# A change to a kernel

A Trainium2 kernel in Tile. Each change is traced through the code before it is run; then its result is given, and at the end why.

## The inputs

From the reference program:

~~~python
kernel_name = 'mk_conv_attn_hybrid_d2_conv_nchw256_a6ef21'
~~~

The reference program's inputs, by name, type and shape:

~~~text
x: float32 [4, 256, 64, 64]
L0_conv_Wq: float32 [256, 256]
L0_conv_bq: float32 [256]
L0_conv_Wk: float32 [256, 256]
L0_conv_bk: float32 [256]
L0_conv_Wv: float32 [256, 256]
L0_conv_bv: float32 [256]
L0_conv_Wo: float32 [256, 256]
L0_conv_bo: float32 [256]
L1_attn_Wp: float32 [128, 256]
L1_attn_bp: float32 [128]
L1_attn_Wg: float32 [1, 128]
L1_ffn_router_w: float32 [8, 256]
L1_ffn_w1: float32 [8, 256, 256]
L1_ffn_b1: float32 [8, 256]
L1_ffn_w2: float32 [8, 256, 256]
L1_ffn_b2: float32 [8, 256]
~~~

## The kernel

This version passes the check below.

~~~python
from contextlib import ExitStack
import concourse.bass as bass
import concourse.tile as tile
from concourse import mybir
from concourse.masks import make_identity
from concourse._compat import with_exitstack
FP = mybir.dt.float32
AF = mybir.ActivationFunctionType
ALU = mybir.AluOpType
AX = mybir.AxisListType
PSUM = bass.MemoryType.PSUM
P = 128
NEG = -1.0e30
def steps(*gens):
    for g in gens:
        yield from g
@with_exitstack
def hybrid_block_kernel(ctx: ExitStack, tc: tile.TileContext, ins: dict, out: bass.AP):
    nc = tc.nc
    x = ins["x"]
    B, C, HW = x.shape
    W = 64
    NC = C // P
    TB = 512
    NT = TB // P
    NBI = HW // TB
    NB = B * NBI
    E = ins["w1b"].shape[0]
    WIN = 64
    GRP = C // 32
    SCALE = float(C) ** -0.5
    EPS = 1e-5
    XBUFS = 3
    TBUFS = 4
    XW = TB + 2 * W
    AHEAD = NBI
    FETCH = 2
    I32, U32 = mybir.dt.int32, mybir.dt.uint32
    ENG = mybir.EngineType
    GROUPS = (*[2] * 13, *[1] * 6)
    assert sum(GROUPS) == NB
    first_of = [sum(GROUPS[:k]) for k in range(len(GROUPS))]
    where = [(k, j) for k, n in enumerate(GROUPS) for j in range(n)]
    U = 2
    UP = U * P
    slots_of = [2 * n * TB // UP for n in GROUPS]
    slots_of[0] -= E - 1
    slots_of[-1] += 2 * (E - 1)
    assert slots_of[0] > 0
    first_slot = [sum(slots_of[:k]) for k in range(len(GROUPS) + 1)]
    SLOTS = max(slots_of)
    N = B * HW
    ROOM = N + UP
    RW = C + 2 * E
    IN_RANGE = "a slot's expert and row are computed on the chip from counts of a known sum"
    const = ctx.enter_context(tc.tile_pool(name="const", bufs=1))
    xsp = ctx.enter_context(tc.tile_pool(name="xsp", bufs=3))
    xp = ctx.enter_context(tc.tile_pool(name="xp", bufs=XBUFS))
    xtp = ctx.enter_context(tc.tile_pool(name="xtp", bufs=TBUFS))
    vp = ctx.enter_context(tc.tile_pool(name="vp", bufs=3))
    w1p = ctx.enter_context(tc.tile_pool(name="w1p", bufs=1))
    w2p = ctx.enter_context(tc.tile_pool(name="w2p", bufs=2))
    w3p = ctx.enter_context(tc.tile_pool(name="w3p", bufs=3))
    w4p = ctx.enter_context(tc.tile_pool(name="w4p", bufs=4))
    rowp = ctx.enter_context(tc.tile_pool(name="rowp", bufs=7))
    w1sp = ctx.enter_context(tc.tile_pool(name="w1sp", bufs=3))
    hbm = ctx.enter_context(tc.tile_pool(name="hbm", bufs=1, space=bass.MemoryType.DRAM))
    ps_a = ctx.enter_context(tc.tile_pool(name="ps_a", bufs=5, space=PSUM))
    ps_s = ctx.enter_context(tc.tile_pool(name="ps_s", bufs=3, space=PSUM))
    xt, xT = {}, {}
    def load_x(g):
        if g >= NB:
            return
        b, i = divmod(g, NBI)
        t = xp.tile([P, NC, XW], FP, tag="x", name=f"x_{g}")
        lo, hi = max(0, i * TB - W), min(HW, i * TB + TB + W)
        at = lo - (i * TB - W)
        nc.sync.dma_start(
            t[:, :, at : at + hi - lo], x[b, :, lo:hi].rearrange("(c p) n -> p c n", p=P)
        )
        xt[g] = t
    def load_xT(g):
        if g >= NB:
            return
        b, i = divmod(g, NBI)
        t = xtp.tile([P, NT, C], FP, tag="xT", name=f"xT_{g}")
        nc.sync.dma_start(
            t, ins["xT"][b, i * TB : (i + 1) * TB, :].rearrange("(t p) c -> p t c", p=P)
        )
        xT[g] = t
    xs_of, stats = {}, {}
    def load_xs(g):
        if g >= NB:
            return
        b, i = divmod(g, NBI)
        pool, tag = (xtp, "xT") if g < NBI and g % 3 else (xsp, "xs")
        t = pool.tile([P, NC, TB], FP, tag=tag, name=f"xs_{g}")
        nc.sync.dma_start(
            t, x[b, :, i * TB : (i + 1) * TB].rearrange("(c p) n -> p c n", p=P)
        )
        xs_of[g] = t
    def channel_stats(g):
        if g >= NB:
            return
        b, i = divmod(g, NBI)
        t = xs_of.pop(g)
        if i == 0:
            stats[b] = w2p.tile([P, NC, NBI, 6], FP, tag="stats", name=f"stats_{b}")
        for c in range(NC):
            inst = nc.vector.bn_stats(stats[b][:, c, i, :], t[:, c, :])
            if b:
                tc.keep_in_program_order(inst)
    for g in range(NBI):
        load_xs(g)
        channel_stats(g)
    for g in range(XBUFS):
        load_x(g)
    def load_const(name, shape, src):
        t = const.tile(shape, FP, tag=name, name=name)
        nc.scalar.dma_start(t, src)
        return t
    def proj_w(*names):
        t = w2p.tile([P, len(names), NC, C], FP, tag="xc", name=names[0])
        for n, name in enumerate(names):
            nc.scalar.dma_start(t[:, n], ins[name].rearrange("(c p) o -> p c o", p=P))
        return (t[:, n] for n in range(len(names)))
    wqT, wkT = proj_w("WqT", "WkT")
    wvT, wo = proj_w("WvT", "Wo")
    bq, bk, bv = (load_const(n, [P, NC], ins[n]) for n in ("bq", "bk", "bv"))
    outb = const.tile([P, C], FP, tag="outb", name="outb")
    nc.scalar.dma_start(outb, ins["bo"].partition_broadcast(P))
    A = ins["WpT"].shape[1]
    wpr = const.tile([P, NC, A + E], FP, tag="wpr", name="wpr")
    nc.scalar.dma_start(wpr[:, :, 0:A], ins["WpT"].rearrange("(c p) a -> p c a", p=P))
    nc.scalar.dma_start(wpr[:, :, A:], ins["rwT"].rearrange("(c p) e -> p c e", p=P))
    bp = load_const("bp", [P, A], ins["bp"].partition_broadcast(P))
    wg = load_const("wg", [P, A], ins["wg"].partition_broadcast(P))
    F1 = NC * C
    w1b = const.tile([P, E, F1 + NC], FP, tag="w1b", name="w1b")
    w2 = const.tile([P, E, NC, C], FP, tag="w2", name="w2")
    b2b = const.tile([P, E, C], FP, tag="b2b", name="b2b")
    def load_experts():
        nc.sync.dma_start(w1b, ins["w1b"].rearrange("e p n -> p e n"))
        for e in range(E):
            nc.sync.dma_start(w2[:, e], ins["w2"][e].rearrange("(c p) f -> p c f", p=P))
        nc.sync.dma_start(b2b, ins["b2"].partition_broadcast(P))
    ident = const.tile([P, P], FP, tag="ident", name="ident")
    make_identity(nc, ident)
    nhalf = const.tile([P, 4], FP, tag="nhalf", name="nhalf")
    nc.gpsimd.memset(nhalf, -0.5)
    gavg = const.tile([P, P], FP, tag="gavg", name="gavg")
    nc.gpsimd.memset(gavg, 1.0 / GRP)
    gview = gavg.rearrange("p (j k) -> p j k", k=GRP)
    nc.gpsimd.affine_select(
        out=gview, in_=gview, compare_op=ALU.is_ge, fill=0.0,
        base=0, pattern=[[-GRP, P // GRP], [0, GRP]], channel_multiplier=1,
    )
    nc.gpsimd.affine_select(
        out=gview, in_=gview, compare_op=ALU.is_ge, fill=0.0,
        base=GRP - 1, pattern=[[GRP, P // GRP], [0, GRP]], channel_multiplier=-1,
    )
    NK = 4 * W
    mask = const.tile([P, NK], FP, tag="mask", name="mask")
    nc.gpsimd.memset(mask, NEG)
    pads = const.tile([P, 3], FP, tag="pads", name="pads")
    nc.gpsimd.memset(pads, NEG)
    for r in range(2):
        part = mask[r * W : (r + 1) * W]
        near = part[:, r * W : (r + 3) * W].rearrange("p (a w) -> p a w", w=W)
        nc.gpsimd.memset(near, 0.0)
        for sign in (1, -1):
            nc.gpsimd.affine_select(
                out=near, in_=near, compare_op=ALU.is_ge, fill=NEG,
                base=1, pattern=[[0, 3], [-sign, W]], channel_multiplier=sign,
            )
        for edge in (0, W - 1):
            nc.gpsimd.affine_select(
                out=pads[r * W : (r + 1) * W], in_=pads[r * W : (r + 1) * W],
                compare_op=ALU.not_equal, fill=0.0,
                base=-edge, pattern=[[0, 3]], channel_multiplier=1,
            )
    logits = []
    for n in range(4):
        t = const.tile([P, NK + 3], FP, tag=f"logits_{n}", name=f"logits_{n}")
        nc.gpsimd.tensor_copy(t[:, NK:], pads)
        logits.append(t)
    band = const.tile([P, P], FP, tag="band", name="band")
    nc.gpsimd.memset(band, 1.0)
    nc.gpsimd.affine_select(
        out=band, in_=band, compare_op=ALU.is_ge, fill=0.0,
        base=0, pattern=[[1, P]], channel_multiplier=-1,
    )
    nc.gpsimd.affine_select(
        out=band, in_=band, compare_op=ALU.is_ge, fill=0.0,
        base=WIN - 1, pattern=[[-1, P]], channel_multiplier=1,
    )
    bandl = const.tile([P, WIN], FP, tag="bandl", name="bandl")
    nc.gpsimd.memset(bandl, 1.0)
    nc.gpsimd.affine_select(
        out=bandl[0:WIN], in_=bandl[0:WIN], compare_op=ALU.is_ge, fill=0.0,
        base=0, pattern=[[1, WIN]], channel_multiplier=-1,
    )
    nc.gpsimd.affine_select(
        out=bandl[WIN:P], in_=bandl[WIN:P], compare_op=ALU.is_ge, fill=0.0,
        base=-1, pattern=[[-1, WIN]], channel_multiplier=1,
    )
    before_ = const.tile([P, P], FP, tag="before", name="before")
    nc.gpsimd.memset(before_, 1.0)
    nc.gpsimd.affine_select(
        out=before_, in_=before_, compare_op=ALU.is_gt, fill=0.0,
        base=0, pattern=[[1, P]], channel_multiplier=-1,
    )
    ones = const.tile([P, P], FP, tag="ones", name="ones")
    nc.gpsimd.memset(ones, 1.0)
    def iota(name, shape, pattern, base=0, by_partition=0):
        t = const.tile(shape, FP, tag=name, name=name)
        nc.gpsimd.iota(
            t, pattern=pattern, base=base, channel_multiplier=by_partition,
            allow_small_or_imprecise_dtypes=True,
        )
        return t
    favour = iota("favour", [P, NT, E], [[0, NT], [-1, E]], base=E)
    region = iota("region", [P, E], [[ROOM, E]])
    place = iota("place", [P, NT], [[P, NT]], by_partition=1)
    upto = const.tile([1, E, E], FP, tag="upto", name="upto")
    nc.gpsimd.memset(upto, 1.0)
    nc.gpsimd.affine_select(
        out=upto, in_=upto, compare_op=ALU.is_ge, fill=0.0,
        base=0, pattern=[[1, E], [-1, E]], channel_multiplier=0,
    )
    slot_no = iota("slot_no", [1, SLOTS], [[1, SLOTS]])
    slot_row = iota("slot_row", [1, SLOTS], [[UP, SLOTS]])
    given = const.tile([1, E], FP, tag="given", name="given")
    nc.gpsimd.memset(given, 0.0)
    base = const.tile([1, E + 1], FP, tag="base", name="base")
    nc.gpsimd.memset(base, float(E * ROOM))
    blank = const.tile([P, U, RW], FP, tag="blank", name="blank")
    nc.gpsimd.memset(blank, 0.0)
    nc.vector.tensor_scalar_add(
        blank[:, :, C + E :].bitcast(U32), place[:, 0:U].unsqueeze(2).to_broadcast([P, U, E]),
        float(N),
    )
    rows_in = hbm.tile([E * ROOM + UP, RW], FP, tag="rows_in", name="rows_in")
    def rows_at(at):
        return rows_in[bass.ds(at, UP), :].rearrange("(t p) r -> p t r", p=P)
    nc.sync.dma_start(rows_at(E * ROOM), blank)
    stored = [
        nc.sync.dma_start(
            out[N:, :].rearrange("(t p) c -> p t c", p=P), blank[:, :, 0:C]
        ).ins
    ]
    def rsqrt(out_, var, eps, n, name):
        ve = w4p.tile([P, 4], FP, tag="ve", name=f"ve_{name}")
        nc.vector.tensor_scalar_add(ve[:, :n], var, eps)
        nc.gpsimd.tensor_tensor(out_, ve[:, :n], nhalf[:, :n], ALU.pow)
    def rsqrt_v(out_, var, eps, n, name):
        def four(tag, dtype=FP):
            return w4p.tile([P, 4], dtype, tag=tag, name=f"{tag}_{name}")[:, :n]
        ve, guess, t = four("nve"), four("guess", I32), four("nt")
        nc.vector.tensor_scalar_add(ve, var, eps)
        nc.vector.tensor_single_scalar(guess, ve.bitcast(I32), 1, op=ALU.arith_shift_right)
        nc.vector.tensor_scalar(guess, guess, -1.0, float(0x5F3759DF), ALU.mult, ALU.add)
        y = guess.bitcast(FP)
        for last in (False, False, True):
            nc.vector.tensor_mul(t, y, y)
            nc.vector.scalar_tensor_tensor(t, t, -0.5, ve, ALU.mult, ALU.mult)
            new = out_ if last else y
            nc.vector.scalar_tensor_tensor(new, t, 1.5, y, ALU.add, ALU.mult)
    qk = const.tile([P, NC, C], FP, tag="qk", name="qk")
    qb = const.tile([P, NC], FP, tag="qb", name="qb")
    vo = const.tile([P, NC, C + 1], FP, tag="vo", name="vo")
    qbk = const.tile([P, 1], FP, tag="qbk", name="qbk")
    bqb = w3p.tile([P, 2, NC, P], FP, tag="xl_tok", name="bqb")
    for ci in range(NC):
        nc.gpsimd.tensor_copy(bqb[:, 0, ci, :], bq[:, ci : ci + 1].to_broadcast([P, P]))
        nc.gpsimd.tensor_copy(bqb[:, 1, ci, :], bv[:, ci : ci + 1].to_broadcast([P, P]))
    def product(dst, pairs, n, name):
        ps = ps_a.tile([P, n], FP, tag="a", name=f"pw_{name}")
        for k, (lhsT, rhs) in enumerate(pairs):
            nc.tensor.matmul(ps, lhsT, rhs, start=(k == 0), stop=(k == NC - 1))
        return ps
    for c in range(NC):
        cols = slice(c * P, (c + 1) * P)
        both = range(NC)
        ps = product(qk, [(wqT[:, o, cols], wkT[:, o, :]) for o in both], C, f"qk{c}")
        nc.scalar.mul(qk[:, c, :], ps, SCALE)
        ps = product(qb, [(wkT[:, o, cols], bq[:, o : o + 1]) for o in both], 1, f"qb{c}")
        nc.scalar.mul(qb[:, c : c + 1], ps, SCALE)
        ps = product(vo, [(wvT[:, o, cols], wo[:, o, :]) for o in both], C, f"vo{c}")
        nc.scalar.copy(vo[:, c, 0:C], ps)
        ps = product(vo, [(wqT[:, o, cols], bk[:, o : o + 1]) for o in both], 1, f"u{c}")
        nc.scalar.mul(vo[:, c, C : C + 1], ps, SCALE)
    ps = product(qbk, [(bqb[:, 0, o, :], bk[:, o : o + 1]) for o in range(NC)], 1, "qbk")
    nc.scalar.mul(qbk, ps, SCALE)
    ps = product(outb, [(bqb[:, 1, o, :], wo[:, o, :]) for o in range(NC)], C, "outb")
    nc.vector.tensor_add(outb, outb, ps)
    mean_c = const.tile([P, P], FP, tag="mean_c", name="mean_c")
    nc.gpsimd.memset(mean_c, 1.0 / C)
    ps = product(wpr, [(mean_c, wpr[:, ci, :]) for ci in range(NC)], A + E, "wpr")
    for ci in range(NC):
        nc.vector.tensor_sub(wpr[:, ci, :], wpr[:, ci, :], ps)
    norm = {}
    def image_norm(b):
        mv = w2p.tile([P, NC, 2], FP, tag="imv", name=f"imv_{b}")
        for c in range(NC):
            nc.vector.bn_aggr(mv[:, c, :], stats[b][:, c].rearrange("p i s -> p (i s)"))
        mean = w2p.tile([P, NC], FP, tag="imean", name=f"imean_{b}")
        nc.vector.tensor_copy(mean, mv[:, :, 0])
        gm = ps_a.tile([P, NC], FP, tag="a", name=f"gm_{b}")
        nc.tensor.matmul(gm, gavg, mean, start=True, stop=True)
        spread = w2p.tile([P, NC], FP, tag="ispread", name=f"ispread_{b}")
        nc.vector.tensor_sub(spread, mean, gm)
        nc.vector.tensor_mul(spread, spread, spread)
        nc.vector.tensor_add(spread, spread, mv[:, :, 1])
        gv = ps_a.tile([P, NC], FP, tag="a", name=f"gv_{b}")
        nc.tensor.matmul(gv, gavg, spread, start=True, stop=True)
        vc = w2p.tile([P, NC], FP, tag="ivc", name=f"ivc_{b}")
        nc.vector.scalar_tensor_tensor(vc, gv, EPS, mv[:, :, 1], ALU.mult, ALU.add)
        rc = w2p.tile([P, NC], FP, tag="irc", name=f"irc_{b}")
        rsqrt_v(rc, vc, EPS * EPS, NC, f"c{b}")
        norm[b] = (mean, rc)
    xn, vt, v0, qt, ct = {}, {}, {}, {}, {}
    def produce(g):
        if g >= NB:
            return
        b, i = divmod(g, NBI)
        if i == 0:
            image_norm(b)
        mean, rc = norm[b]
        t = xn[g] = xt.pop(g)
        lo = W if i == 0 else 0
        hi = XW - W if i == NBI - 1 else XW
        for c in range(NC):
            tc.keep_in_program_order(nc.vector.tensor_scalar(
                t[:, c, lo:hi], t[:, c, lo:hi], mean[:, c : c + 1], rc[:, c : c + 1],
                ALU.subtract, ALU.mult,
            ))
        if lo:
            nc.gpsimd.memset(t[:, :, 0:lo], 0.0)
        if hi < XW:
            nc.gpsimd.memset(t[:, :, hi:XW], 0.0)
        yield
        v = vp.tile([P, NT, C + 1], FP, tag="v", name=f"v_{g}")
        vt[g] = v
        if i == 0:
            v0[b] = w1p.tile([P, C + 1], FP, tag="v0", name=f"v0_{b}")
        for j in range(0 if i == 0 else 1, NT + 1):
            ps = ps_a.tile([P, C + 1], FP, tag="a", name=f"psv_{g}_{j}")
            for ci in range(NC):
                nc.tensor.matmul(
                    ps, t[:, ci, j * P : (j + 1) * P], vo[:, ci, :],
                    start=(ci == 0), stop=(ci == NC - 1),
                )
            nc.scalar.copy(v[:, j - 1, :] if j else v0[b], ps)
            if j == 2:
                yield
        yield
        first = v0[b] if i == 0 else vt[g - 1][:, NT - 1, :]
        qdotb = w2p.tile([P, NT], FP, tag="qdotb", name=f"qdotb_{g}")
        ct[g] = qdotb
        H = P // 2
        nc.scalar.activation(
            qdotb[0:H, 0:1], first[H:P, C : C + 1], AF.Identity, bias=qbk[H:P]
        )
        nc.scalar.activation(
            qdotb[0:H, 1:NT], v[H:P, 0 : NT - 1, C], AF.Identity, bias=qbk[H:P]
        )
        nc.scalar.activation(qdotb[H:P, :], v[0:H, :, C], AF.Identity, bias=qbk[0:H])
        q = w2p.tile([P, NC, TB], FP, tag="q", name=f"q_{g}")
        qt[g] = q
        for co in range(NC):
            ps = ps_a.tile([P, TB], FP, tag="a", name=f"psq_{g}_{co}")
            for ci in range(NC):
                nc.tensor.matmul(
                    ps, qk[:, ci, co * P : (co + 1) * P], t[:, ci, W : W + TB],
                    start=(ci == 0), stop=(ci == NC - 1),
                )
            nc.scalar.activation(q[:, co, :], ps, AF.Identity, bias=qb[:, co : co + 1])
            if co == NC - 1:
                tc.keep_in_program_order(nc.vector.tensor_add(
                    xT[g], xT[g], outb.unsqueeze(1).to_broadcast([P, NT, C])
                ))
            yield
    def token_norm(srcs, name, rsqrt=rsqrt):
        mv = w2p.tile([P, NT, 2], FP, tag="tmv", name=f"tmv_{name}")
        for t, src in enumerate(srcs):
            st = w4p.tile([P, 6], FP, tag="tst", name=f"tst_{name}_{t}")
            nc.vector.bn_stats(st, src)
            nc.vector.bn_aggr(mv[:, t, :], st)
        rstd = w2p.tile([P, NT], FP, tag="trstd", name=f"trstd_{name}")
        rsqrt(rstd, mv[:, :, 1], 1e-5, NT, name)
        return mv, rstd
    wxs, sums, table, norm1 = {}, {}, {}, {}
    hots, chosens, tokens = {}, {}, {}
    dispatched = {k: [] for k in range(len(GROUPS))}
    latest = []
    def paced(inst):
        if latest:
            tc.add_manual_dep(
                inst.ins, latest[-1].name,
                mybir.DependencyInfo(mybir.DependencyClass.Sync, mybir.DependencyReason.DATA),
                reason="pace of the indirect transfers",
            )
        return inst
    def attend(g):
        if g >= NB:
            return
        b, i = divmod(g, NBI)
        t_, v, q, x1T = xn.pop(g), vt[g], qt.pop(g), xT[g]
        first = v0[b] if i == 0 else vt[g - 1][:, NT - 1, :]
        def softmax(pair):
            top = w4p.tile([P, 2], FP, tag="stop", name=f"stop_{g}_{pair}")
            rows = []
            for u in range(2):
                t = pair + u
                ps = ps_a.tile([P, NK], FP, tag="a", name=f"pss_{g}_{t}")
                for ci in range(NC):
                    nc.tensor.matmul(
                        ps, q[:, ci, t * P : (t + 1) * P], t_[:, ci, t * P : t * P + NK],
                        start=(ci == 0), stop=(ci == NC - 1),
                    )
                s = logits[t]
                nc.vector.tensor_tensor_reduce(
                    out=s[:, 0:NK], in0=ps, in1=mask, scale=1.0, scalar=pads[:, 0:1],
                    op0=ALU.add, op1=ALU.max, accum_out=top[:, u : u + 1],
                )
                rows.append(s)
            qdotb = ct[g][:, pair : pair + 2]
            nc.vector.tensor_add(top, top, qdotb)
            nc.vector.tensor_sub(top, qdotb, top)
            pe = w2p.tile([P, 2, NK + 3], FP, tag="pe", name=f"pe_{g}_{pair}")
            den = w4p.tile([P, 2], FP, tag="den", name=f"den_{g}_{pair}")
            for u in range(2):
                nc.scalar.activation(
                    pe[:, u, :], rows[u], AF.Exp, bias=top[:, u : u + 1],
                    accum_out=den[:, u : u + 1],
                )
            nc.vector.reciprocal(den, den)
            return pe, den
        def apply(pair, pe, den):
            pt = ps_a.tile([P, 2, 2, P], FP, tag="a", name=f"ptp_{g}_{pair}")
            for u in range(2):
                for j in range(2):
                    nc.tensor.transpose(pt[:, u, j, :], pe[:, u, j * P : (j + 1) * P], ident)
            pT = w2p.tile([P, 2, 2, P], FP, tag="pT", name=f"pT_{g}_{pair}")
            latest.append(nc.scalar.copy(pT, pt).ins)
            yield
            ps = ps_a.tile([P, 2, C], FP, tag="a", name=f"psc_{g}_{pair}")
            for u in range(2):
                t = pair + u
                vals = (v[:, t - 1, 0:C] if t else first[:, 0:C], v[:, t, 0:C])
                for j in range(2):
                    nc.tensor.matmul(
                        ps[:, u, :], pT[:, u, j, :], vals[j], start=(j == 0), stop=(j == 1)
                    )
            for u in range(2):
                nc.vector.scalar_tensor_tensor(
                    x1T[:, pair + u, :], ps[:, u, :], den[:, u : u + 1], x1T[:, pair + u, :],
                    ALU.mult, ALU.add,
                )
            yield
        got = [softmax(0)]
        yield
        got.append(softmax(2))
        yield
        yield from apply(0, *got[0])
        yield from apply(2, *got[1])
        load_x(g + XBUFS)
        norm1[g] = token_norm([x1T[:, t, :] for t in range(NT)], f"a{g}")
    def tail(g):
        if not 0 <= g < NB:
            return
        b, i = divmod(g, NBI)
        x1T = xT.pop(g)
        xc = w2p.tile([P, NC, TB], FP, tag="xc", name=f"xc_{g}")
        for c in range(NC):
            pt = ps_a.tile([P, TB], FP, tag="a", name=f"ptx_{g}_{c}")
            for t in range(NT):
                nc.tensor.transpose(
                    pt[:, t * P : (t + 1) * P], x1T[:, t, c * P : (c + 1) * P], ident
                )
            nc.scalar.copy(xc[:, c, :], pt)
        yield
        mv, rstd = norm1.pop(g)
        pj = w2p.tile([P, NT, A], FP, tag="pj", name=f"pj_{g}")
        y8 = w2p.tile([P, NT, E], FP, tag="y8", name=f"y8_{g}")
        for pair in range(0, NT, 2):
            ps = ps_a.tile([P, 2, A + E], FP, tag="a", name=f"psp_{g}_{pair}")
            for u in range(2):
                t = pair + u
                for ci in range(NC):
                    nc.tensor.matmul(
                        ps[:, u, :], xc[:, ci, t * P : (t + 1) * P], wpr[:, ci, :],
                        start=(ci == 0), stop=(ci == NC - 1),
                    )
            for u in range(2):
                t = pair + u
                nc.vector.scalar_tensor_tensor(
                    pj[:, t, :], ps[:, u, 0:A], rstd[:, t : t + 1], bp, ALU.mult, ALU.add
                )
            nc.vector.tensor_copy(y8[:, pair : pair + 2, :], ps[:, :, A:])
            yield
        nc.scalar.activation(pj, pj, AF.Tanh)
        nc.vector.tensor_mul(pj, pj, wg.unsqueeze(1).to_broadcast([P, NT, A]))
        z = w2p.tile([P, NT], FP, tag="z", name=f"z_{g}")
        nc.vector.tensor_reduce(z, pj, AX.X, ALU.add)
        yield
        nc.scalar.activation(z, z, AF.Exp, scale=-1.0)
        yield
        wx = w2p.tile([P, NT, C + 1 + E], FP, tag="wx", name=f"wx_{g}")
        wxs[g] = wx
        nc.vector.tensor_scalar_add(z, z, 1.0)
        nc.vector.reciprocal(wx[:, :, C], z)
        gr = w2p.tile([P, NT], FP, tag="gr", name=f"gr_{g}")
        nc.vector.tensor_mul(gr, wx[:, :, C], rstd)
        for t in range(NT):
            nc.vector.tensor_scalar(
                wx[:, t, 0:C], x1T[:, t, :], mv[:, t, 0:1], gr[:, t : t + 1],
                ALU.subtract, ALU.mult,
            )
        nc.vector.tensor_mul(
            wx[:, :, C + 1 :], y8, gr.unsqueeze(2).to_broadcast([P, NT, E])
        )
        yield
        wl = w1p.tile([P, NT, C + 1 + E], FP, tag="wl", name=f"wl_{g}")
        if i == 0:
            nc.vector.memset(wl[WIN:P, 0, :], 0.0)
        else:
            nc.scalar.copy(wl[WIN:P, 0, :], wxs[g - 1][WIN:P, NT - 1, :])
        nc.scalar.copy(wl[WIN:P, 1:NT, :], wx[WIN:P, 0 : NT - 1, :])
        nc.scalar.copy(wl[0:WIN], wx[0:WIN])
        yield
        t2 = x1T
        lg = w2p.tile([P, NT, E], FP, tag="lg", name=f"lg_{g}")
        for t in range(NT):
            ps = ps_a.tile([P, C + 1 + E], FP, tag="a", name=f"psw_{g}_{t}")
            nc.tensor.matmul(ps[0:WIN], bandl, wl[:, t, :], start=True, stop=True)
            nc.tensor.matmul(ps[WIN:P], band[:, WIN:P], wx[:, t, :], start=True, stop=True)
            rden = w4p.tile([P, 1], FP, tag="rden", name=f"rden_{g}_{t}")
            nc.vector.reciprocal(rden, ps[:, C : C + 1])
            nc.vector.scalar_tensor_tensor(
                t2[:, t, :], ps[:, 0:C], rden, x1T[:, t, :], ALU.mult, ALU.add
            )
            nc.vector.scalar_tensor_tensor(
                lg[:, t, :], ps[:, C + 1 :], rden, y8[:, t, :], ALU.mult, ALU.add
            )
            if t == 1:
                yield
        mv, rstd = token_norm([t2[:, t, :] for t in range(NT)], f"f{g}", rsqrt_v)
        tok = w3p.tile([P, NT, RW], FP, tag="xl_tok", name=f"tok_{g}")
        for t in range(NT):
            nc.vector.tensor_scalar(
                tok[:, t, 0:C], t2[:, t, :], mv[:, t, 0:1], rstd[:, t : t + 1],
                ALU.subtract, ALU.mult,
            )
        scale = w2p.tile([P, 2, NT], FP, tag="scale", name=f"scale_{g}")
        nc.vector.tensor_scalar_add(scale[:, 0, :], rstd, 1.0)
        nc.vector.scalar_tensor_tensor(
            scale[:, 1, :], mv[:, :, 0], -1.0, rstd, ALU.mult, ALU.mult
        )
        for t in range(NT):
            nc.scalar.activation(
                t2[:, t, :], t2[:, t, :], AF.Identity,
                scale=scale[:, 0, t : t + 1], bias=scale[:, 1, t : t + 1],
            )
        inst = nc.sync.dma_start(
            out[g * TB : (g + 1) * TB, :].rearrange("(t p) c -> p t c", p=P), t2
        ).ins
        tc.declare_no_dep(inst, group="adds", reason="sums of other blocks' rows")
        tc.add_to_no_dep_group("stores", inst)
        stored.append(inst)
        load_xT(g + TBUFS)
        yield
        all_e = [P, NT, E]
        hot = hots[g] = w2p.tile([P, 2, NT, E], FP, tag="hot", name=f"hot_{g}")
        comb = w2p.tile([P, 2, NT], FP, tag="comb", name=f"comb_{g}")
        best = w2p.tile([P, 2, NT], FP, tag="best", name=f"best_{g}")
        for c in range(2):
            nc.vector.tensor_reduce(best[:, c, :], lg, AX.X, ALU.max)
            at = w2p.tile(all_e, FP, tag="at", name=f"at_{g}_{c}")
            nc.vector.tensor_tensor(
                at, lg, best[:, c, :].unsqueeze(2).to_broadcast(all_e), ALU.is_ge
            )
            nc.vector.tensor_mul(at, at, favour)
            first = w2p.tile([P, NT], FP, tag="first", name=f"first_{g}_{c}")
            nc.vector.tensor_reduce(first, at, AX.X, ALU.max)
            nc.vector.tensor_tensor(
                hot[:, c], at, first.unsqueeze(2).to_broadcast(all_e), ALU.is_equal
            )
            if c == 0:
                nc.vector.scalar_tensor_tensor(lg, hot[:, 0], NEG, lg, ALU.mult, ALU.add)
        diff = w2p.tile([P, NT], FP, tag="diff", name=f"diff_{g}")
        nc.vector.tensor_sub(diff, best[:, 0, :], best[:, 1, :])
        nc.vector.tensor_mul(diff, diff, rstd)
        nc.scalar.activation(diff, diff, AF.Tanh, scale=0.5)
        nc.vector.tensor_scalar(comb[:, 0, :], diff, 0.5, 0.5, ALU.mult, ALU.add)
        nc.vector.tensor_scalar(comb[:, 1, :], diff, -0.5, 0.5, ALU.mult, ALU.add)
        chosen = w2p.tile([P, NT, E], FP, tag="chosen", name=f"chosen_{g}")
        nc.vector.tensor_add(chosen, hot[:, 0], hot[:, 1])
        weight = w2p.tile([P, 2, NT, E], FP, tag="weight", name=f"weight_{g}")
        nc.vector.tensor_mul(
            weight, hot, comb.unsqueeze(3).to_broadcast([P, 2, NT, E])
        )
        nc.vector.tensor_add(tok[:, :, C : C + E], weight[:, 0], weight[:, 1])
        nc.vector.tensor_scalar_add(
            tok[:, :, C + E :].bitcast(U32), place.unsqueeze(2).to_broadcast([P, NT, E]),
            float(g * TB),
        )
        chosens[g] = chosen
        tokens[g] = tok
        yield
    def ranks(g):
        if not 0 <= g < NB:
            return
        k, j = where[g]
        n_blocks = GROUPS[k]
        hot = hots.pop(g)
        chosen, tok = chosens.pop(g), tokens.pop(g)
        yield
        yield
        psk = ps_a.tile([P, 2, NT, E], FP, tag="a", name=f"psk2_{g}")
        flat = chosen.rearrange("p t e -> p (t e)")
        nc.tensor.matmul(
            psk[:, 0].rearrange("p t e -> p (t e)"), before_, flat, start=True, stop=True
        )
        nc.tensor.matmul(
            psk[:, 1].rearrange("p t e -> p (t e)"), ones, flat, start=True, stop=True
        )
        so_far = w2p.tile([P, NT + 1, E], FP, tag="so_far", name=f"so_far_{g}")
        nc.vector.tensor_copy(so_far[:, 0, :], region if g == 0 else sums[g - 1][:, NT, :])
        for t in range(NT):
            nc.vector.tensor_add(so_far[:, t + 1, :], so_far[:, t, :], psk[:, 1, t, :])
        sums[g] = so_far
        row = w2p.tile([P, NT, E], FP, tag="row", name=f"row_{g}")
        nc.vector.tensor_add(row, psk[:, 0], so_far[:, 0:NT, :])
        own = w2p.tile([P, 2, NT, E], FP, tag="own", name=f"own_{g}")
        nc.vector.tensor_mul(own, hot, row.unsqueeze(1).to_broadcast([P, 2, NT, E]))
        rowf = w2p.tile([P, 2, NT], FP, tag="rowf", name=f"rowf_{g}")
        nc.vector.tensor_reduce(rowf, own, AX.X, ALU.add)
        rows = w3p.tile([P, 2, NT], U32, tag="rows", name=f"rows_{g}")
        nc.vector.tensor_copy(rows, rowf)
        yield
        def dispatch(inst):
            for i in range(k + 1):
                tc.declare_no_dep(
                    inst, group=f"dispatch_{i}", reason="no two tokens have one row"
                )
            tc.declare_no_dep(inst, group="fetch", reason="fetched rows are not written again")
            tc.add_to_no_dep_group(f"dispatch_{k}", inst)
            dispatched[k].append(inst)
            return inst
        def give(t, c):
            return nc.gpsimd.indirect_dma_start(
                out=rows_in[:, :],
                out_offset=bass.IndirectOffsetOnAxis(ap=rows[:, c, t : t + 1], axis=0),
                in_=tok[:, t, :], in_offset=None,
            )
        for t in range(NT):
            for c in range(2):
                if not first_of[3] <= g < NB - 2:
                    give_rows(0, k)
                    dispatch(paced(give(t, c)).ins)
                else:
                    waiting.append((k, lambda t=t, c=c: in_turn(
                        dispatch(give(t, c).ins), adds[-1:], given_rows
                    )))
            yield
        if j < n_blocks - 1:
            return
        n_slots, final = slots_of[k], g == NB - 1
        if final:
            pad = w2p.tile([1, E], I32, tag="pad", name=f"pad_{k}")
            nc.vector.tensor_copy(pad, so_far[0:1, NT, :])
            for e in range(E):
                at = nc.values_load(
                    pad[0:1, e : e + 1], engines=[ENG.SP], min_val=0, max_val=E * ROOM - UP,
                    skip_runtime_bounds_check_because=IN_RANGE,
                )
                dispatch(nc.sync.dma_start(rows_at(at), blank).ins)
            yield
        def small(name, shape=(1, E), dtype=FP):
            return w1p.tile(list(shape), dtype, tag=name, name=f"{name}_{k}")
        full = small("full", dtype=I32)
        nc.vector.scalar_tensor_tensor(
            full, so_far[0:1, NT, :], float(UP - 1) if final else 0.0, region[0:1],
            ALU.add, ALU.subtract,
        )
        nc.vector.tensor_single_scalar(full, full, UP.bit_length() - 1, op=ALU.arith_shift_right)
        slots, ends, end, start = small("slots"), small("ends", (1, E, E)), small("end"), small("start")
        nc.vector.tensor_copy(slots, full)
        nc.vector.tensor_sub(slots, slots, given)
        nc.vector.tensor_mul(ends, upto, slots.unsqueeze(1).to_broadcast([1, E, E]))
        nc.vector.tensor_reduce(end, ends, AX.X, ALU.add)
        nc.vector.tensor_sub(start, end, slots)
        step = small("step")
        nc.vector.tensor_sub(base[:, 0:E], given, start)
        nc.vector.scalar_tensor_tensor(
            base[:, 0:E], base[:, 0:E], float(UP), region[0:1], ALU.mult, ALU.add
        )
        nc.vector.tensor_sub(step, base[:, 1:], base[:, 0:E])
        yield
        nc.vector.tensor_scalar(start, start, -1.0, float(n_slots), ALU.mult, ALU.add)
        nc.vector.scalar_tensor_tensor(start, start, 0.0, slots, ALU.max, ALU.min)
        nc.vector.tensor_add(given, given, start)
        by_e = [1, n_slots, E]
        past = w1p.tile([1, SLOTS, E], FP, tag="past", name=f"past_{k}")[:, 0:n_slots]
        nc.vector.tensor_tensor(
            past, slot_no[:, 0:n_slots].unsqueeze(2).to_broadcast(by_e),
            end.unsqueeze(1).to_broadcast(by_e), ALU.is_ge,
        )
        which = small("which", (1, SLOTS))[:, 0:n_slots]
        nc.vector.tensor_reduce(which, past, AX.X, ALU.add)
        tab = table[k] = w3p.tile([1, 2, SLOTS], I32, tag="tab", name=f"tab_{k}")
        nc.vector.tensor_scalar_min(tab[:, 0, 0:n_slots], which, float(E - 1))
        yield
        nc.vector.tensor_mul(past, past, step.unsqueeze(1).to_broadcast(by_e))
        first_row = small("first_row", (1, SLOTS))[:, 0:n_slots]
        nc.vector.tensor_reduce(first_row, past, AX.X, ALU.add)
        nc.vector.scalar_tensor_tensor(
            first_row, first_row, base[:, 0:1], slot_row[:, 0:n_slots], ALU.add, ALU.add
        )
        nc.vector.tensor_scalar_min(tab[:, 1, 0:n_slots], first_row, float(E * ROOM))
        ready.append(k)
        yield
    ready = []
    adds = []
    waiting, given_rows = [], []
    def in_turn(inst, others, own):
        for d in others:
            tc.add_manual_dep(
                inst, d.name,
                mybir.DependencyInfo(
                    mybir.DependencyClass.NoSync, mybir.DependencyReason.SCHED_ONLY
                ),
                reason="order of the indirect transfers",
            )
        own.append(inst)
    def give_rows(n, k=None):
        while waiting and (n > 0 or k is not None and waiting[0][0] <= k):
            waiting.pop(0)[1]()
            n -= 1
    def experts():
        total = first_slot[-1]
        of = [(k, n) for k in range(len(GROUPS)) for n in range(slots_of[k])]
        def load(m, what, engines, most):
            k, n = of[m]
            return nc.values_load(
                table[k][0:1, what, n : n + 1], engines=list(engines), min_val=0,
                max_val=most, skip_runtime_bounds_check_because=IN_RANGE,
            )
        def expert_of(m, engines=(ENG.PE, ENG.DVE)):
            return load(m, 0, engines, E - 1)
        def fetch(m):
            k = of[m][0]
            assert k in ready
            give_rows(0, k)
            at = load(m, 1, [ENG.SP], E * ROOM)
            xs = rowp.tile([P, U, RW], FP, tag="xs", name=f"sx_{m}")
            inst = nc.sync.dma_start(xs, rows_at(at)).ins
            for i in range(k + 1, len(GROUPS)):
                tc.declare_no_dep(
                    inst, group=f"dispatch_{i}", reason="its rows are of groups up to its own"
                )
            tc.add_to_no_dep_group("fetch", inst)
            for d in dispatched[k]:
                tc.add_manual_dep(
                    inst, d.name,
                    mybir.DependencyInfo(mybir.DependencyClass.Sync, mybir.DependencyReason.DATA),
                    reason="rows of the slot",
                )
            return xs
        def matrix(m):
            e = expert_of(m, [ENG.Activation])
            w1s = w1sp.tile([P, F1 + NC], FP, tag="w1s", name=f"w1s_{m}")
            nc.scalar.copy(w1s, w1b[:, e, :])
            return w1s
        def pixels(m, xs):
            pt = ps_s.tile([P, NC, UP], FP, tag="s", name=f"ptx_{m}")
            for c in range(NC):
                for t in range(U):
                    nc.tensor.transpose(
                        pt[:, c, t * P : (t + 1) * P], xs[:, t, c * P : (c + 1) * P], ident
                    )
            xc = w2p.tile([P, NC, UP], FP, tag="sxc", name=f"xc_{m}")
            nc.scalar.copy(xc, pt)
            return xc
        def hidden(m, w1s, xc):
            ps = ps_s.tile([P, NC, UP], FP, tag="s", name=f"psh_{m}")
            for f in range(NC):
                for ci in range(NC):
                    o = ci * C + f * P
                    nc.tensor.matmul(
                        ps[:, f, :], w1s[:, o : o + P], xc[:, ci, :],
                        start=(ci == 0), stop=(ci == NC - 1),
                    )
            h = w2p.tile([P, NC, UP], FP, tag="sh", name=f"h_{m}")
            for f in range(NC):
                inst = nc.scalar.activation(
                    h[:, f, :], ps[:, f, :], AF.Gelu, bias=w1s[:, F1 + f : F1 + f + 1]
                )
            latest.append(inst.ins)
            return h
        def output(m, e, h, xs):
            ps = ps_s.tile([P, U, C], FP, tag="s", name=f"psy_{m}")
            ys = xs[:, :, 0:C]
            done[m] = xs
            for t in range(U):
                for f in range(NC):
                    nc.tensor.matmul(
                        ps[:, t, :], h[:, f, t * P : (t + 1) * P], w2[:, e, f, :],
                        start=(f == 0), stop=(f == NC - 1),
                    )
                nc.vector.tensor_add(ys[:, t, :], ps[:, t, :], b2b[:, e, :])
                nc.vector.tensor_scalar_mul(
                    ys[:, t, :], ys[:, t, :], xs[:, t, bass.ds(e + C, 1)]
                )
                yield
        def add(m, xs):
            k, n = of[m]
            behind = adds[-U:]
            if n == 0:
                at = 1 + sum(GROUPS[:k])
                behind = behind + stored[0 if k == 0 else at : at + GROUPS[k]]
            for t in range(U):
                inst = nc.gpsimd.indirect_dma_start(
                    out=out, out_offset=bass.IndirectOffsetOnAxis(
                        ap=xs[:, t, C + E : C + E + 1].bitcast(U32), axis=0
                    ),
                    in_=xs[:, t, 0:C], in_offset=None, compute_op=ALU.add,
                ).ins
                tc.declare_no_dep(
                    inst, group="stores", keep=behind, reason="rows of a later group's blocks"
                )
                tc.declare_no_dep(
                    inst, group="adds", keep=behind, reason="behind the slot before, no other"
                )
                for d in behind:
                    tc.add_manual_dep(
                        inst, d.name,
                        mybir.DependencyInfo(
                            mybir.DependencyClass.Sync, mybir.DependencyReason.DATA
                        ),
                        reason="sums of one row",
                    )
                tc.add_to_no_dep_group("adds", inst)
                in_turn(inst, given_rows[-2:], [])
                adds.append(inst)
            give_rows(2)
        raw = {m: fetch(m) for m in range(FETCH)}
        xcs, hs, done = {}, {}, {}
        for m in range(-2, total + 1):
            if FETCH <= m + 2 + FETCH < total:
                raw[m + 2 + FETCH] = fetch(m + 2 + FETCH)
            if m + 2 < total:
                xcs[m + 2] = matrix(m + 2), pixels(m + 2, raw[m + 2])
            yield
            if 0 <= m + 1 < total:
                hs[m + 1] = expert_of(m + 1), hidden(m + 1, *xcs.pop(m + 1))
            yield
            if m > 0:
                add(m - 1, done.pop(m - 1))
            if 0 <= m < total:
                yield from output(m, *hs.pop(m), raw.pop(m))
    for g in range(TBUFS):
        load_xT(g)
    for _ in produce(0):
        pass
    STEPS, LAG = {NB: 14, NB + 1: 8}, 0.35
    begins = [at + 2 + LAG for at in first_of[1:]] + [NB + 2.0]
    knots = [(at, max(0, n - FETCH - 1)) for at, n in zip(begins, first_slot)]
    stream, done = experts(), 0
    def follow(at):
        nonlocal done
        due = 0
        for (a, m), (b, n) in zip(knots, knots[1:]):
            if at >= a:
                due = m + (n - m) * min(1.0, (at - a) / (b - a))
        while done < 2 * U * due:
            done += 1
            next(stream, None)
    for g in range(AHEAD, AHEAD + 2):
        load_xs(g)
    for g in range(NB + 2):
        load_xs(g + AHEAD + 2)
        channel_stats(g + AHEAD)
        gens = [attend(g), ranks(g - 2), tail(g - 1), produce(g + 1)]
        if g == 1:
            load_experts()
        n = 0
        while gens:
            for gen in list(gens):
                if next(gen, gens) is gens:
                    gens.remove(gen)
                    continue
                n += 1
                follow(g + min(n / STEPS.get(g, 27), 0.999))
    for _ in stream:
        pass
def kernel(**inputs):
    import numpy as np
    import concourse.bacc as bacc
    from concourse.bass_utils import run_bass_kernel_spmd
    def chunks(v):
        return np.moveaxis(v.reshape(*v.shape[:-1], -1, P), -1, 0)
    x = np.asarray(inputs["x"])
    B, C, H, W = x.shape
    conv, attn, ffn = (
        lambda n, k=k: np.asarray(inputs[k + n]) for k in ("L0_conv_", "L1_attn_", "L1_ffn_")
    )
    laid = {
        "x": x.reshape(B, C, H * W),
        "xT": np.moveaxis(x.reshape(B, C, H * W), 1, 2),
        **{n + "T": conv(n).T for n in ("Wq", "Wk", "Wv")},
        "Wo": conv("Wo"),
        **{n: chunks(conv(n)) for n in ("bq", "bk", "bv")},
        "bo": conv("bo"),
        "WpT": attn("Wp").T,
        "bp": attn("bp"),
        "wg": attn("Wg").reshape(-1),
        "rwT": ffn("router_w").T,
        "w1b": np.concatenate(
            [
                np.moveaxis(ffn("w1").reshape(-1, C // P, P, C), 1, 2).reshape(-1, P, C // P * C),
                np.moveaxis(ffn("b1").reshape(-1, C // P, P), 1, 2),
            ],
            axis=2,
        ),
        "w2": ffn("w2"),
        "b2": ffn("b2"),
    }
    nc = bacc.Bacc("TRN2", target_bir_lowering=False, num_devices=1)
    arrays, aps = {}, {}
    for name, a in laid.items():
        a = np.ascontiguousarray(a)
        arrays[f"in_{name}"] = a
        aps[name] = nc.dram_tensor(f"in_{name}", a.shape, FP, kind="ExternalInput").ap()
    out = nc.dram_tensor("out", (B * H * W + 2 * P, C), FP, kind="ExternalOutput").ap()
    with tile.TileContext(nc) as tc:
        hybrid_block_kernel(tc, aps, out)
    r = run_bass_kernel_spmd(nc, [arrays], core_ids=[0])
    return np.moveaxis(r.results[0]["out"][: B * H * W].reshape(B, H, W, C), -1, 1)
~~~

## The check

Each version is built for the chip and then run in the instruction-level simulator with its race detector on. The run must end, and the outputs must be finite and agree with the reference within bounds. A version can fail by a data race, a semaphore race, a deadlock, NaN or inf, wrong values, a read of memory that it has not written, or a refusal by the build. The simulator fills memory that was never written with NaN and refuses most reads of bytes that still belong to an earlier tile. Tile gives a tile its slot at its first write; tiles of one tag take their slots in the order in which the code first writes them, while other ready work may be reordered; a deadlock over slots is found when the kernel is built.

## Change 1, to the kernel above

~~~diff
--- before.py
+++ after.py
@@ -159,14 +159,14 @@
         out=gview, in_=gview, compare_op=ALU.is_ge, fill=0.0,
         base=GRP - 1, pattern=[[GRP, P // GRP], [0, GRP]], channel_multiplier=-1,
     )
-    NK = 4 * W
+    NK = 3 * W
     mask = const.tile([P, NK], FP, tag="mask", name="mask")
     nc.gpsimd.memset(mask, NEG)
     pads = const.tile([P, 3], FP, tag="pads", name="pads")
     nc.gpsimd.memset(pads, NEG)
     for r in range(2):
         part = mask[r * W : (r + 1) * W]
-        near = part[:, r * W : (r + 3) * W].rearrange("p (a w) -> p a w", w=W)
+        near = part.rearrange("p (a w) -> p a w", w=W)
         nc.gpsimd.memset(near, 0.0)
         for sign in (1, -1):
             nc.gpsimd.affine_select(
@@ -179,11 +179,15 @@
                 compare_op=ALU.not_equal, fill=0.0,
                 base=-edge, pattern=[[0, 3]], channel_multiplier=1,
             )
-    logits = []
+    logits, exps = [], []
     for n in range(4):
         t = const.tile([P, NK + 3], FP, tag=f"logits_{n}", name=f"logits_{n}")
         nc.gpsimd.tensor_copy(t[:, NK:], pads)
         logits.append(t)
+    for n in range(2):
+        t = const.tile([P, 2, NK + 2 * W], FP, tag=f"exps_{n}", name=f"exps_{n}")
+        nc.gpsimd.memset(t, 0.0)
+        exps.append(t)
     band = const.tile([P, P], FP, tag="band", name="band")
     nc.gpsimd.memset(band, 1.0)
     nc.gpsimd.affine_select(
@@ -415,10 +419,12 @@
                 t = pair + u
                 ps = ps_a.tile([P, NK], FP, tag="a", name=f"pss_{g}_{t}")
                 for ci in range(NC):
-                    nc.tensor.matmul(
-                        ps, q[:, ci, t * P : (t + 1) * P], t_[:, ci, t * P : t * P + NK],
-                        start=(ci == 0), stop=(ci == NC - 1),
-                    )
+                    for r in (0, W):
+                        at = t * P + r
+                        nc.tensor.matmul(
+                            ps[r : r + W], q[:, ci, at : at + W], t_[:, ci, at : at + NK],
+                            start=(ci == 0), stop=(ci == NC - 1),
+                        )
                 s = logits[t]
                 nc.vector.tensor_tensor_reduce(
                     out=s[:, 0:NK], in0=ps, in1=mask, scale=1.0, scalar=pads[:, 0:1],
@@ -428,11 +434,11 @@
             qdotb = ct[g][:, pair : pair + 2]
             nc.vector.tensor_add(top, top, qdotb)
             nc.vector.tensor_sub(top, qdotb, top)
-            pe = w2p.tile([P, 2, NK + 3], FP, tag="pe", name=f"pe_{g}_{pair}")
+            pe = exps[pair // 2]
             den = w4p.tile([P, 2], FP, tag="den", name=f"den_{g}_{pair}")
             for u in range(2):
                 nc.scalar.activation(
-                    pe[:, u, :], rows[u], AF.Exp, bias=top[:, u : u + 1],
+                    pe[:, u, W : W + NK + 3], rows[u], AF.Exp, bias=top[:, u : u + 1],
                     accum_out=den[:, u : u + 1],
                 )
             nc.vector.reciprocal(den, den)
@@ -441,7 +447,11 @@
             pt = ps_a.tile([P, 2, 2, P], FP, tag="a", name=f"ptp_{g}_{pair}")
             for u in range(2):
                 for j in range(2):
-                    nc.tensor.transpose(pt[:, u, j, :], pe[:, u, j * P : (j + 1) * P], ident)
+                    for r in (0, W):
+                        own, at = slice(r, r + W), W - r + j * P
+                        nc.tensor.transpose(
+                            pt[:, u, j, own], pe[own, u, at : at + P], ident[own, own]
+                        )
             pT = w2p.tile([P, 2, 2, P], FP, tag="pT", name=f"pT_{g}_{pair}")
             latest.append(nc.scalar.copy(pT, pt).ins)
             yield
@@ -449,9 +459,15 @@
             for u in range(2):
                 t = pair + u
                 vals = (v[:, t - 1, 0:C] if t else first[:, 0:C], v[:, t, 0:C])
-                for j in range(2):
+                for r in (0, W):
+                    own, j = slice(r, r + W), r // W
                     nc.tensor.matmul(
-                        ps[:, u, :], pT[:, u, j, :], vals[j], start=(j == 0), stop=(j == 1)
+                        ps[own, u, :], pT[:, u, j, own], vals[j], start=True, stop=False
+                    )
+                for r in (0, W):
+                    own, j = slice(r, r + W), 1 - r // W
+                    nc.tensor.matmul(
+                        ps[own, u, :], pT[own, u, j, own], vals[j][own], start=False, stop=True
                     )
             for u in range(2):
                 nc.vector.scalar_tensor_tensor(
@@ -505,10 +521,9 @@
         z = w2p.tile([P, NT], FP, tag="z", name=f"z_{g}")
         nc.vector.tensor_reduce(z, pj, AX.X, ALU.add)
         yield
-        nc.scalar.activation(z, z, AF.Exp, scale=-1.0)
-        yield
         wx = w2p.tile([P, NT, C + 1 + E], FP, tag="wx", name=f"wx_{g}")
         wxs[g] = wx
+        nc.scalar.activation(z, z, AF.Exp, scale=-1.0)
         nc.vector.tensor_scalar_add(z, z, 1.0)
         nc.vector.reciprocal(wx[:, :, C], z)
         gr = w2p.tile([P, NT], FP, tag="gr", name=f"gr_{g}")
@@ -657,8 +672,7 @@
             )
         for t in range(NT):
             for c in range(2):
-                if not first_of[3] <= g < NB - 2:
-                    give_rows(0, k)
+                if g < first_of[2]:
                     dispatch(paced(give(t, c)).ins)
                 else:
                     waiting.append((k, lambda t=t, c=c: in_turn(
@@ -893,7 +907,7 @@
                     gens.remove(gen)
                     continue
                 n += 1
-                follow(g + min(n / STEPS.get(g, 27), 0.999))
+                follow(g + min(n / STEPS.get(g, 26), 0.999))
     for _ in stream:
         pass
 def kernel(**inputs):
~~~

### Trace

1. Inventory, in diff order.
   - `NK` goes from 256 to 192. `mask` becomes [128,192], and `near` covers each half's whole row.
   - Two const tiles `exps_0/1` of [128,2,320] are added and zeroed on gpsimd.
   - The score matmuls split into halves of 64 queries in one tag "a" bank.
   - `pe` of w2p is replaced by `exps[pair // 2]`, and Exp writes columns 64..258.
   - Transposes split by partition half.
   - The value matmuls become one K=128 and one K=64 matmul per half.
   - In `tail` one yield goes and the Exp of `z` moves.
   - Indirect gives go direct only for g < 4, and the `give_rows(0, k)` before them goes.
   - The default step divisor goes from 27 to 26.

2. Space. `exps` adds 2·2·320·4 = 5120 bytes. The removed `pe` frees 2·2·259·4 = 4144, the four logits 4·64·4 = 1024 and `mask` 256. The net is −304 bytes before padding. PSUM tags and counts stay at 5+3 banks.

3. Do the scores read the right columns? For t=3, r=64, `at` = 448 and `at + NK` = 640 = `XW`, in bounds. Before, query half r used columns r..r+191 of the 256 and the mask removed the rest; now only those are computed. `mask` rows 0–63 and 64–127 both hold the 3×64 band, which matches.

4. Do the interleaved groups clear each other? The order is ci=0 r=0 start, ci=0 r=64 start, ci=1 r=0, ci=1 r=64. Outputs are partitions 0–63 (quadrants 0,1) and 64–127 (quadrants 2,3). The Trainium skill's PSUM page confines a start's clearing to the bank and the quadrants written, so the second start leaves the first half's bits alone. K=128 on both, so there are no row tiles here. `tensor_tensor_reduce` then reads a fully written [128,192] bank.

5. Exp writes `pe[:, u, 64:259]`: 192 scores plus 3 pads, and `rows[u]` is also 195 wide. Columns 0–63 and 259–319 keep the memset zero, so no unwritten bytes are read. `den` sums the same live terms as before, because masked entries contributed zero.

6. Transposes.
   - r=0: `at` = 64, 192, giving columns 64:192 and 192:320 of partitions 0–63.
   - r=64: `at` = 0, 128, giving 0:128 and 128:256 of partitions 64–127.
   - For r=0, absolute key k sits at column 64+k. For r=64 the window starts at key 64 and sits at column 64, so key k is column k. Both align.
   - Do pads leak? For r=0, j=1, columns 256..258 land in rows 64..66 of `pT[:, u, 1, 0:64]`, and they can be nonzero. The only reader of that block is `pT[own, u, j, own]` with own = 0:64, so rows 64–66 are not used.
   - `ident[own, own]` is a 64×64 identity on the same partitions as the input. Every column of `pt` is written.

7. Values. For r=0, the K=128 matmul takes j=0 (keys 0–127), then rows 0:64 of j=1 (keys 128–191). For r=64, the K=128 matmul takes j=1 (keys 128–255), then rows 64:128 of j=0 (keys 64–127). `vals[j][own]` starts on the same partition as `pT[own]`. Flags: each half starts once in its own quadrants, and the second matmul finds its bits set and adds. u=1's start clears u=0's bits only after u=0 has finished in queue order, and the data stays. The sums are right.

8. Can PE writes collide? The transposes alternate K=64 at partitions 0 and 64, hence different row tiles, both writing all 128 partitions of the `pt` bank. The Trainium skill's PSUM page says writes from different row tiles of one mode into one bank × quadrant can collide on silicon, since only queue order separates them. That is a true exposure of the chip. The same skill's TensorE page says matmuls start and complete in program order, and the two halves write disjoint columns. Whether the race detector models overlapping row tiles is not shown by any printed line. The K=64 value matmuls of r=0 and r=64 write different quadrants, so the measured bank × quadrant condition is absent there.

9. Reuse of `exps`. Block g+1's Exp into `exps[0]` must follow block g's transposes. They are accesses to one const tile, and Tile records that write-after-read. Both pairs are read in `apply` before the next `attend` writes, so the edges run forward in code order.

10. `tail`. `z`'s Exp, add and reciprocal stay in order; Tile adds the cross-engine waits. The removed yield only moves emission. A middle iteration, g=8, gives attend 6, ranks 7, tail 9, produce 5, about 27 resumptions against 26, capped at 0.999. Does `assert k in ready` hold? Group k becomes ready in iteration first_of[k+1]+1, and its first fetch is due no earlier than first_of[k+1]+2.35. The last group's fetch waits for 34 or the final drain, after ready at 33. There is margin.

11. Deferred gives for g=4,5 (group 2). g=4's enter `waiting` in iteration 6, g=5's in iteration 7. The first fetch of group 2, about 8.35, calls `give_rows(0, k)`, which empties what the `give_rows(2)` of `add` has left of them. `tok_4`'s slot (3 buffers) is next written by `tok_7` in tail resume 8 of iteration 8, near 8.96. So the reads precede the reuse in code, and no slot cycle forms. `rows_7` comes later still, in iteration 9.

12. Last trips. g=30 enters at 32, flushed by 33.35. g=31 enters at 33, flushed by group 18's first fetch in the drain. `dispatched[k]` is filled inside the lambda before that fetch loops over it. The final pads now precede the gives; they write rows from each expert's end onward, disjoint from token rows, and both are in `dispatched[18]`. With g<4, `waiting` is empty at the direct gives, so the deleted flush had nothing to do there.

13. `in_turn(..., adds[-1:], given_rows)` accepts an empty `adds`. Its edges point to earlier-emitted instructions, so no ordering cycle arises.

14. Weighing. Indices, flags, lifetimes and ordering close. The riskiest access is the pair of half-partition transposes into one `pt` bank. It is possible only if row-tile overlap is modelled; in-order matmuls writing disjoint `own` columns close it for values. The forecast is a pass, with a PSUM bank conflict as the main alternative.

Verdict before the run: it passes the check (chance of passing: 69 in 100).

### Result

The version failed with a data race.

~~~text
PsumBankConflict: PSUM bank conflict (core 0): PE WRITE(ptp_0_0_432) and the earlier PE WRITE(ptp_0_0_432) both use PSUM bank 4, partitions 0-31, and nothing orders them: the earlier instruction is PE instruction #59 and engine PE is only synchronized with PE instructions through #54. PSUM collision: two Tensor Engine matmuls from different row tiles (stationary operands at SBUF partitions 0 and 64, tiling mode 64x128) write the same PSUM bank quadrant (partitions 0-127 and 0-127) without ordering. The PE array runs different row tiles of one tiling mode concurrently; on trn2 this is NRT error 1004 (PSUM_COLLISION) at 4 or more fp32 columns per matmul and silently wrong sums at 1-2 columns.
Prior Instruction I-433 :  PE Matmult out=[dt.float32@ptp_0_0_432_set:[[512, 128], [1, 64]]] in=[dt.float32@ident_159_set:[[128, 64], [1, 64]], dt.float32@exps_0_200_set+64:[[640, 64], [1, 128]]] start_tensor_calc=True stop_tensor_calc=True is_transpose=True tile_size=(64, 128) tile_position=(0, 0) 
Current Instruction I-434 :  PE Matmult out=[dt.float32@ptp_0_0_432_set+64:[[512, 128], [1, 64]]] in=[dt.float32@ident_159_set+8256:[[128, 64], [1, 64]], dt.float32@exps_0_200_set+40960:[[640, 64], [1, 128]]] start_tensor_calc=True stop_tensor_calc=True is_transpose=True tile_size=(64, 128) tile_position=(64, 0) 
~~~

## Trying a fix

Step 8 found it. I-433 and I-434 are its transposes with stationary operands at partitions 0 and 64, both writing all 128 partitions of `ptp_0_0_432` in bank 4. Disjoint `own` columns do not help; here each row tile of the transposes gets its own PSUM tile.

~~~diff
--- before.py
+++ after.py
@@ -445,14 +445,16 @@
             return pe, den
         def apply(pair, pe, den):
-            pt = ps_a.tile([P, 2, 2, P], FP, tag="a", name=f"ptp_{g}_{pair}")
-            for u in range(2):
-                for j in range(2):
-                    for r in (0, W):
-                        own, at = slice(r, r + W), W - r + j * P
+            pT = w2p.tile([P, 2, 2, P], FP, tag="pT", name=f"pT_{g}_{pair}")
+            for r in (0, W):
+                own = slice(r, r + W)
+                pt = ps_a.tile([P, 2, 2, W], FP, tag="a", name=f"ptp_{g}_{pair}_{r}")
+                for u in range(2):
+                    for j in range(2):
+                        at = W - r + j * P
                         nc.tensor.transpose(
-                            pt[:, u, j, own], pe[own, u, at : at + P], ident[own, own]
+                            pt[:, u, j, :], pe[own, u, at : at + P], ident[own, own]
                         )
-            pT = w2p.tile([P, 2, 2, P], FP, tag="pT", name=f"pT_{g}_{pair}")
-            latest.append(nc.scalar.copy(pT, pt).ins)
+                copied = nc.scalar.copy(pT[:, :, :, own], pt).ins
+            latest.append(copied)
             yield
             ps = ps_a.tile([P, 2, C], FP, tag="a", name=f"psc_{g}_{pair}")
~~~

Each half's four transposes now share one row tile and one bank, and two live tiles never share a bank. The copies fill all columns of `pT`. Tag "a" keeps its 5 slots but serves one more short-lived tile per pair; nothing holds it while waiting for a later one. The K=64 value matmuls write separate quadrants. What remains is a hidden fault in those matmuls or in the deferred gives, which the first message may have masked. Chance of passing: 80 in 100.

The patched version passed the check.

The run confirms that one `pt` tile per half removes the conflict; the patched version was not run on a chip. This cures the fault: transposes of different row tiles no longer share a live bank. The split windows, `exps` and half-sized value matmuls all stay. It gives up one copy per pair for two, and takes two tag "a" tiles where one served. The K=64 value matmuls needed no mending.

## Why change 1 failed

The deciding rule is on the Trainium skill's PSUM page: two TensorE writes from different row tiles of one tiling mode may not be in one bank × quadrant at once, and disjoint columns do not help. Tile leaves two TensorE accesses to one bank of one tile in queue order only.

Before the change each transpose read `pe[:, u, j * P : (j + 1) * P]` on all 128 partitions, so there was a single row tile and queue order was enough.

On a chip. The message says that on trn2 such a pair is error 1004: each write is 64 fp32 columns on 128 partitions, above the 4 at which the skill page measured that error. That measurement counts columns per matmul; the page does not say that transposes were among the cases.

The trace in hindsight. Step 8 found the exact pair and rule, then set it aside: "Whether the race detector models overlapping row tiles is not shown by any printed line." The check fails on a data race, and step 8 had itself recalled that the chip can collide here, so the printed code was enough to forecast a failure: `pe[own, ...]` at partitions 0 and 64, output `pt[:, ...]` in one bank.

Its comfort, that matmuls complete in program order and write disjoint columns, does not answer a collision counted by bank × quadrant; the PSUM page makes row tiles the exception. Step 14 repeated that comfort.

Step 8's pass on the value matmuls holds for the r=0 and r=64 K=64 pair, in different quadrants; the patched version keeps them unchanged and passes. Step 10's 27 resumptions recount from the yields: 6 + 7 + 9 + 5 at g=8, where `ranks(6)` does not close its group.

Step 12 puts the final pads before the gives of g=31, and leaves those gives to group 18's first fetch. That is too wide: `add` ends with `give_rows(2)`, and the slots followed in iteration 33 already hand out some of them before the pads. Its conclusion holds all the same, because pads and gives write disjoint rows and both are in `dispatched[18]` before that fetch.

To carry over. When a TensorE operation is split along its input partitions into row tiles, check whether pieces of one tiling mode write the same PSUM bank and quadrants; disjoint columns and queue order do not separate them. Where they do, give each row tile its own PSUM tile; pieces that write different quadrants, like the K=64 value matmuls here, may share one.
